# A change to a kernel

A Trainium2 kernel in Tile. Each change is traced through the code before it is run; then its result is given, and at the end why.

## The inputs

The reference program's inputs, by name, type and shape:

~~~text
x: float32 [2, 1024, 256]
ctx_1024: float32 [2, 77, 256]
mask_BxSxS2_ik1: int32 [2, 1024, 77]
L0_attn_Wq: float32 [256, 256]
L0_attn_Wk: float32 [256, 256]
L0_attn_Wv: float32 [256, 256]
L0_attn_rel_table: float32 [511, 16]
L0_attn_gamma: float32 [256]
L0_attn_beta: float32 [256]
L0_xattn_Wq: float32 [16, 256, 16]
L0_xattn_Wk: float32 [16, 256, 16]
L0_xattn_Wv: float32 [16, 256, 16]
L0_xattn_Wu: float32 [256, 256]
L0_xattn_bu: float32 [256]
L0_ffn_W1: float32 [8, 256, 1024]
L0_ffn_b1: float32 [8, 1024]
L0_ffn_W2: float32 [8, 1024, 256]
L0_ffn_b2: float32 [8, 256]
L0_ffn_gate_W: float32 [256, 8]
L0_ffn_shared_W: float32 [256, 256]
L0_ffn_shared_b: float32 [256]
L0_ffn_gamma: float32 [256]
L0_ffn_beta: float32 [256]
~~~

## The kernel

This version passes the check below. Parts that the changes do not touch are left out, as marked.

~~~python
from contextlib import ExitStack
import concourse.bass as bass
import concourse.tile as tile
from concourse import mybir
from concourse.masks import make_identity
from concourse._compat import with_exitstack
F32 = mybir.dt.float32
I32 = mybir.dt.int32
AF = mybir.ActivationFunctionType
ALU = mybir.AluOpType
AX = mybir.AxisListType
P = 128
B = 2
S = 1024
D = 256
H = 16
DH = 16
N = B * S
NT = N // P
QT = S // P
NG = 4
T2 = 77
E = 8
HID = 1024
NH = HID // P
LAG = 10
NP = (2 * N - E * P) // (2 * P)
NS = (2 * N + E * (P - 1)) // P
LEAST = 2 * N // P
NTE = NP + NS - 2 * NP
EB = N // P
FLAT = 510
M_TAB = 1016
@with_exitstack
def decoder_kernel(
# ... lines 36 to 52 left out
    f_b1: bass.AP,
    f_w2: bass.AP,
    f_b2: bass.AP,
    f_gate: bass.AP,
    f_sw: bass.AP,
# ... lines 58 to 61 left out
):
    nc = tc.nc
    const = ctx.enter_context(tc.tile_pool(name="const", bufs=1))
    small = ctx.enter_context(tc.tile_pool(name="small", bufs=4))
    work = ctx.enter_context(tc.tile_pool(name="work", bufs=2))
    psum = ExitStack()
    ctx.enter_context(psum)
    def banks(name, bufs):
        return psum.enter_context(tc.tile_pool(name=name, bufs=bufs, space=bass.MemoryType.PSUM))
    ring = banks("ring", 8)
    def one(name):
        return ring.tile([P, 512], F32, tag="one", name=name)
    by_dve, by_act = nc.vector.tensor_copy, nc.scalar.copy
    moments, tokens = {}, {}
    dram = ctx.enter_context(tc.tile_pool(name="dram", bufs=1, space=bass.MemoryType.DRAM))
    xnd = dram.tile([N, D], F32, name="xnd")
    pairs = dram.tile([2 * N, D], F32, name="pairs")
    xs = const.tile([P, NT, D], F32, name="xs")
    xf = x.rearrange("b s d -> (b s) d")
    outf = out.rearrange("b s d -> (b s) d")
    def load_x(c):
        nc.sync.dma_start(
            out=xs[:, 4 * c : 4 * c + 4, :],
            in_=xf[512 * c : 512 * c + 512, :].rearrange("(t p) d -> p t d", p=P),
        )
    def load_rows(src, name, cols, pool=const, eng=nc.scalar):
        t = pool.tile([P, 2, cols], F32, name=name)
        eng.dma_start(out=t, in_=src.rearrange("(kc p) f -> p kc f", p=P))
        return t
    def load_bcast(src, name, pool=const):
        t = pool.tile([P, D], F32, name=name)
        nc.sync.dma_start(out=t, in_=src.rearrange("(o d) -> o d", o=1).to_broadcast([P, D]))
        return t
    def load_heads(src, name, pool, eng):
        t = pool.tile([P, 2, H, DH], F32, name=name)
        for kc in range(2):
            eng.dma_start(
                out=t[:, kc, :, :], in_=src[:, kc * P : (kc + 1) * P, :].rearrange("h p k -> p h k")
            )
        return t.rearrange("p kc h k -> p kc (h k)")
    ident = const.tile([P, P], F32, name="ident")
    nhalf = const.tile([P, NT], F32, name="nhalf")
    xnT = const.tile([P, 2, N], F32, name="xnT")
    keep = ExitStack()
    kp = keep.enter_context(tc.tile_pool(name="keep", bufs=1))
    bias_o = kp.tile([P, B, QT, D], F32, name="bias_o")
    att = ExitStack()
    at1 = att.enter_context(tc.tile_pool(name="at1", bufs=1))
    at2 = att.enter_context(tc.tile_pool(name="at2", bufs=2))
    first = ExitStack()
    fst = first.enter_context(tc.tile_pool(name="fst", bufs=1))
    def norm_scale(mv, n, eps):
        r = small.tile([P, 4], F32, tag="rstd", name="rstd")
        nc.vector.tensor_scalar(r[:, :n], mv[:, :, 1], eps, None, ALU.add)
        nc.gpsimd.tensor_tensor(r[:, :n], r[:, :n], nhalf[:, :n], ALU.pow)
        return r
    def stats(src, n):
        st = small.tile([P, 4, 6], F32, tag="bnst", name="bnst")
        mv = small.tile([P, 4, 2], F32, tag="bnmv", name="bnmv")
        for t in range(n):
            nc.vector.bn_stats(st[:, t, :], src[:, t, :])
            nc.vector.bn_aggr(mv[:, t, :], st[:, t, :])
        return mv[:, :n, :]
    def measure(c, ts=range(4), src=None):
        if src is None:
            src = xs[:, 4 * c : 4 * c + 4, :]
        if c not in moments:
            moments[c] = (
                small.tile([P, 4, 6], F32, tag="bnst", name=f"bnst{c}"),
                small.tile([P, 4, 2], F32, tag="bnmv", name=f"bnmv{c}"),
            )
        st, mv = moments[c]
        for t in ts:
            nc.vector.bn_stats(st[:, t, :], src[:, t, :])
            nc.vector.bn_aggr(mv[:, t, :], st[:, t, :])
    def deviation(c, eps=1e-5):
        tokens[c] = norm_scale(moments[c][1], 4, eps)
    def offsets(c, live=None, dst=None):
        mv, r = moments.pop(c)[1], tokens[c]
        if live is not None:
            nc.vector.tensor_tensor(r[:, :4], r[:, :4], live, ALU.mult)
        off = small.tile([P, 4], F32, tag="off", name=f"off{c}")
        nc.vector.scalar_tensor_tensor(off, mv[:, :, 0], -1.0, r[:, :4], ALU.mult, ALU.mult)
        if dst is None:
            dst = work.tile([P, 4, D], F32, tag="xn", name="xn")
        tokens[c] = r, off, dst
    def scale(c, ts=range(4), src=None):
        r, off, xn = tokens[c]
        if src is None:
            src = xs[:, 4 * c : 4 * c + 4, :]
        for t in ts:
            nc.scalar.activation(
                xn[:, t, :], src[:, t, :], AF.Identity,
                bias=off[:, t : t + 1], scale=r[:, t : t + 1],
            )
    def turned(c, kc, copy):
        xn = tokens[c][2]
        pt = one("pxT")
        for t in range(4):
            nc.tensor.transpose(
                pt[:, t * P : (t + 1) * P], xn[:, t, kc * P : (kc + 1) * P], ident
            )
        copy(xnT[:, kc, 512 * c : 512 * c + 512], pt)
    def add_rows(c, row):
        src = xs[:, 4 * c : 4 * c + 4, :]
        nc.gpsimd.tensor_tensor(src, src, row.unsqueeze(1).to_broadcast([P, 4, D]), ALU.add)
    def affine_residual(o, dst, c, gamma, eps):
        mv = stats(o, 4)
        r = norm_scale(mv, 4, eps)
        for t in range(4):
            nc.vector.scalar_tensor_tensor(
                o[:, t, :], o[:, t, :], mv[:, t, 0:1], gamma, ALU.subtract, ALU.mult
            )
        for t in range(4):
            nc.vector.scalar_tensor_tensor(
                dst[:, t, :], o[:, t, :], r[:, t : t + 1], xs[:, 4 * c + t, :], ALU.mult, ALU.add
            )
    scrap = const.tile([P, 6048], F32, name="scrap")
    tab = scrap[:, :M_TAB]
    flat_of = at1.tile([P, 1], F32, name="flat_of")
    vaug = at1.tile([P, QT, H, 32, B], F32, name="vaug")
    own, extra, use = (
        [const.tile([P, 1], F32, name=f"{n}{i}") for i in range(2)] for n in ("own", "extra", "use")
    )
    shifts = [at1.tile([P, 4, NG, 32], F32, name=f"shift{i}") for i in range(2)]
    vx = const.tile([P, B, H, 2, DH], F32, name="vx")
    hsel = const.tile([P, 4], F32, name="hsel")
    wqk, raws = {}, {}
    ordered = tc.manual_schedule(
        engines={nc.tensor.engine, nc.vector.engine, nc.scalar.engine, nc.gpsimd.engine}
    )
    ordered.__enter__()
    make_identity(nc, ident)
    nc.gpsimd.memset(nhalf, -0.5)
    load_x(0)
    for name, src in (("wk", a_wk), ("wq", a_wq)):
        raws[name] = load_rows(src, f"{name}raw", D, fst)
    load_x(1)
    wv = load_rows(a_wv, "wv", D, fst, nc.sync)
    load_x(2)
    load_x(3)
    for a in range(8):
        nc.sync.dma_start(out=flat_of[16 * a : 16 * a + 16, :], in_=a_relT[:, FLAT : FLAT + 1])
    cx = fst.tile([P, B, D], F32, name="cx")
    for b in range(B):
        nc.sync.dma_start(out=cx[:T2, b, :], in_=context[b])
    cwk = load_heads(c_wk, "cwk", fst, nc.sync)
    cwv = load_heads(c_wv, "cwv", fst, nc.sync)
    mk = fst.tile([P, NT, T2], I32, name="mk")
    nc.sync.dma_start(out=mk, in_=mask.rearrange("b (t p) k -> p (b t) k", p=P))
    beta_a = load_bcast(a_beta, "beta_a")
    i32 = ident.rearrange("p (g r) -> p g r", r=32)
    for i in range(2):
        nc.vector.tensor_reduce(own[i], i32[:, :, DH * i : DH * i + DH], AX.XY, ALU.add)
# ... lines 216 to 233 left out
    def rest_of_loads():
        nc.vector.tensor_copy(tab[:, FLAT - 7 :], flat_of.to_broadcast([P, M_TAB - FLAT + 7]))
        for a in range(8):
            nc.sync.dma_start(
                out=tab[16 * a : 16 * a + 16, : FLAT + 1 - a], in_=a_relT[:, a : FLAT + 1]
            )
    def clear(kt):
        part = vaug[:, kt : kt + 2]
        for k in range(2):
            nc.gpsimd.memset(part[:, k, :, DH:, :], 0.0)
            nc.gpsimd.memset(part[:, k, :, DH, :], 1.0)
    def clear_rest():
        for m in shifts:
            nc.gpsimd.memset(m, 0.0)
        nc.gpsimd.memset(vx, 0.0)
    gamma_a = load_bcast(a_gamma, "gamma_a")
    bu = load_bcast(c_bu, "bu")
    fgw = const.tile([P, 2, E], F32, name="fgw")
    nc.sync.dma_start(out=fgw, in_=f_gate.rearrange("(kc p) f -> p kc f", p=P))
    cwq = load_heads(c_wq, "cwq", const, nc.sync)
    cwu = const.tile([P, 2, D], F32, name="cwu")
    nc.sync.dma_start(out=cwu, in_=c_wu.rearrange("(kc p) f -> p kc f", p=P))
    def scale_tokens(c):
        mv, r = moments.pop(c)[1], tokens[c]
        xn = work.tile([P, 4, D], F32, tag="xn", name="xn")
# ... lines 259 to 285 left out
    def add_values():
        nc.gpsimd.tensor_tensor(vsum, vaug[:, 0, :, 0:DH, :], vaug[:, 1, :, 0:DH, :], ALU.add)
        for kt in range(2, QT):
            nc.gpsimd.tensor_tensor(vsum, vsum, vaug[:, kt, :, 0:DH, :], ALU.add)
# ... lines 290 to 346 left out
    mb = const.tile([P, NT, T2], F32, name="mb")
    live = const.tile([P, NT], F32, name="live")
    cxT = fst.tile([P, 2, B, T2], F32, name="cxT")
    kbd = const.tile([P, 2, B, 4, T2], F32, name="kbd")
    def context_turn():
        pc = one("pc").rearrange("p (kc f) -> p kc f", kc=2)
        for kc in range(2):
            for b in range(B):
                nc.tensor.transpose(
                    pc[:, kc, b * T2 : (b + 1) * T2],
                    cx[:T2, b, kc * P : (kc + 1) * P],
                    ident[:T2, :T2],
                )
        nc.scalar.copy(cxT.rearrange("p kc b t -> p kc (b t)"), pc[:, :, : B * T2])
    def context_keys(G):
        pk = one("pk")
        for kc in range(2):
# ... lines 364 to 378 left out
        for kc in range(2):
# ... lines 380 to 391 left out
    def mask_bias():
        nc.gpsimd.tensor_scalar(mb, mk, 0, -1000000000.0, ALU.is_equal, ALU.mult)
    def find_live():
        nc.vector.tensor_reduce(live, mb, AX.X, ALU.max)
        nc.vector.tensor_scalar(live, live, 0.0, None, ALU.is_ge)
# ... lines 397 to 399 left out
    def project(w, name, j):
# ... lines 401 to 403 left out
        for kc in range(2):
# ... lines 405 to 416 left out
        for i in range(2):
            if j == 0:
                units[w, "k", i] = at2.tile([P, S], F32, tag=f"kT{i}", name=f"kT{i}_{w}")
# ... lines 420 to 424 left out
    def stream_a(n, hh):
        h, r = n // 8, n % 8
        b, g, qb = halves[h]
        if h not in largest:
            largest[h] = at2.tile([P, 4, 4, 2], F32, tag="mx", name=f"mx{h}", bufs=3)
        qt, kh = r // 2, r % 2
        s = one("sA")
        r0, q0 = 32 * hh, 512 * qb + P * qt
# ... lines 433 to 443 left out
    def find_shift(h):
        i = halves[h][1] % 2
        nc.vector.tensor_reduce(
            shifts[i][:, :, :, DH * (1 - i)], largest.pop(h), AX.X, ALU.max, negate=True
        )
    def shift_queries(h):
# ... lines 450 to 452 left out
        qh = at2.tile([P, 512], F32, tag="qB", name=f"qB{h}")
# ... lines 454 to 468 left out
    def stream_b(m, hh):
        h, kt = m // 8, m % 8
        b, g, qb = halves[h]
        r0 = 32 * hh
# ... lines 473 to 480 left out
        powers[m, hh] = atp.tile([P, 512], F32, tag="pt", name="pt")
        nc.scalar.activation(powers[m, hh], s, AF.Exp, scale=1.0 / 16.0)
    sums = {}
    def times_v(m, copy=by_act):
# ... lines 485 to 495 left out
        if kt == 0:
            sums[h] = atp.tile([P, 512], F32, tag="avs", name=f"avs{h}", bufs=2)
            copy(sums[h], av)
            return
        part = atp.tile([P, 512], F32, tag="part", name=f"part{m}", bufs=3)
        copy(part, av)
        nc.gpsimd.tensor_tensor(sums[h], sums[h], part, ALU.add)
    def collect(h):
        b, g, qb = halves[h]
        if (b, qb) not in outs:
            outs[b, qb] = kp.tile([P, 4, D], F32, tag="o", name=f"o{b}{qb}", bufs=2)
        o, avs = outs[b, qb], sums.pop(h)
        rs = small.tile([P, 4, 4], F32, tag="rs", name="rs")
# ... lines 509 to 527 left out
    acc = scrap[:, : NT * D].rearrange("p (t d) -> p t d", d=D)
    PTs, oTs = {}, {}
    def query(c, G, copy):
        pq = one("pq")
        for kc in range(2):
            nc.tensor.matmul(
                pq,
                lhsT=cwq[:, kc, P * G : P * G + P],
                rhs=xnT[:, kc, 512 * c : 512 * c + 512],
                start=(kc == 0),
                stop=(kc == 1),
            )
        copy(qxs[c % 2][:, G, :], pq)
# ... lines 541 to 556 left out
    def masked(i):
        st = sts[i % 4]
        off = mb[:, i, :].unsqueeze(1).to_broadcast([P, 4, T2])
        for k, s in enumerate(scored.pop(i)):
            nc.vector.tensor_tensor(
                st[:, 4 * k : 4 * k + 4, :], s.rearrange("p (j t) -> p j t", t=T2), off, ALU.add
            )
        maxima[i] = small.tile([P, H], F32, tag="cm", name="cm")
        nc.vector.tensor_reduce(maxima[i], st, AX.X, ALU.max)
    def less(i):
        st, cm = sts[i % 4], maxima.pop(i)
        nc.gpsimd.tensor_tensor(st, st, cm.unsqueeze(2).to_broadcast([P, H, T2]), ALU.subtract)
    def exps(i):
        nc.scalar.activation(sts[i % 4], sts[i % 4], AF.Exp)
    def sums_of(i):
        maxima[i] = small.tile([P, H], F32, tag="cs", name="cs")
        nc.vector.tensor_reduce(maxima[i], sts[i % 4], AX.X, ALU.add)
        nc.vector.reciprocal(maxima[i], maxima[i])
    def shares(i):
        st, cs = sts[i % 4], maxima.pop(i)
        nc.gpsimd.tensor_tensor(st, st, cs.unsqueeze(2).to_broadcast([P, H, T2]), ALU.mult)
    def turn(i):
        c, t = i // 4, i % 4
        if c not in PTs:
            PTs[c] = cr2.tile([P, H, 512], F32, tag="PT", name=f"PT{c}")
        st = sts[i % 4]
        for k in range(4):
            pp = one("ppT").rearrange("p (h f) -> p h f", f=P)
            for h in range(4):
                nc.tensor.transpose(pp[:T2, h, :], st[:, 4 * k + h, :], ident)
            nc.scalar.copy(PTs[c][:T2, 4 * k : 4 * k + 4, P * t : P * t + P], pp[:T2, :, :])
    def attend(c, G):
        b, PT = c // 2, PTs[c]
        if c not in oTs:
            oTs[c] = cr2.tile([P, 2, 512], F32, tag="oT", name=f"oT{c}")
# ... lines 592 to 616 left out
    def alive(c):
        return live[:, 4 * c : 4 * c + 4]
    def norm(c):
        scale(c)
        nc.sync.dma_start(
            out=xnd[512 * c : 512 * c + 512, :].rearrange("(t p) d -> p t d", p=P),
            in_=tokens[c][2],
        )
# ... lines 625 to 640 left out
    def choose(g):
        t0, t1 = groups[g]
        ts = slice(t0, t1)
        shape = [P, t1 - t0, E]
        lg = logits[:, ts, :]
        cand = cr1.tile([P, NT // 2, E], F32, tag="cand", name="cand")[:, : t1 - t0, :]
        for i in range(2):
            top, hot = tops[:, i, ts], hots[:, i, ts, :]
            best = cr1.tile([P, NT // 2], F32, tag="best", name="best")[:, : t1 - t0]
# ... lines 650 to 663 left out
    def earlier_than(g):
        t1 = groups[g][0]
        nc.vector.tensor_reduce(
            earlier, taken[:, :t1, :].rearrange("p t e -> p e t"), AX.X, ALU.add
        )
    def rank_of(g):
        t0, t1 = groups[g]
        n = t1 - t0
        prk = one("prk")[:, : n * E].rearrange("p (t e) -> p t e", e=E)
        parts = [(before, taken[:, t0:t1, :], 0)]
# ... lines 674 to 684 left out
    def place(g):
        t0, t1 = groups[g]
        prk = ranked.pop(g)
        n, ts = t1 - t0, slice(t0, t1)
        at = cr1.tile([P, NT // 2, E], F32, tag="at", name="at")[:, :n, :]
        nc.vector.tensor_tensor(at, prk, lane.unsqueeze(1).to_broadcast([P, n, E]), ALU.add)
        sel = cr1.tile([P, 2, NT // 2, E], F32, tag="sel", name="sel")[:, :, :n, :]
# ... lines 692 to 694 left out
        slot = cr1.tile([P, 2 * n], F32, tag=f"slot{n}", name="slot", bufs=2)
# ... lines 696 to 698 left out
        slot_i = cr1.tile([P, 2 * n], I32, tag=f"slot_i{n}", name="slot_i", bufs=2)
        part_i = cr1.tile([P, 2, 2 * n], I32, tag=f"part_i{n}", name="part_i", bufs=2)
        part = rt.tile([P, 2, 2 * n], F32, name=f"part{t0}")
# ... lines 702 to 706 left out
    def hots_of(c, i):
        part, t = placed[max(c - 1, 0)], 4 if c == 1 else 0
        if c not in hot:
            if c == 3:
                hot[c] = last_col, scrap[:, 4096:5120].rearrange("p (j f) -> p j f", j=8)
            else:
                hot[c] = tuple(cr1.tile([P, 8, P], F32, tag=n, name=n) for n in ("col", "row"))
# ... lines 714 to 727 left out
    def invert(c):
        col, row = hot[c]
        pin = inverted[c] = one("pin")[:, :P]
        for j in range(8):
            nc.tensor.matmul(
                pin, lhsT=col[:, j, :], rhs=row[:, j, :], start=(j == 0), stop=(j == 7)
            )
    def filled(c):
        if c == 0:
            nc.vector.tensor_copy(places, inverted[c])
        else:
            nc.vector.tensor_tensor(places, places, inverted[c], ALU.add)
# ... lines 740 to 795 left out
        def on(job, *args):
            return lambda: job(outs[divmod(c, 2)], *args)
        def half(o, u, other, op):
            o2 = o[:, 2 * u : 2 * u + 2, :]
            nc.gpsimd.tensor_tensor(*other(o2, u), op)
        def times_gamma(o2, u):
            return o2, o2, gamma_a.unsqueeze(1).to_broadcast([P, 2, D])
        def plus_x(o2, u):
            x2 = xs[:, 4 * c + 2 * u : 4 * c + 2 * u + 2, :]
            return x2, x2, o2
# ... lines 806 to 840 left out
    for n in range(steps + 1):
# ... lines 842 to 845 left out
        if n == 9:
            first.close()
            atp = att.enter_context(tc.tile_pool(name="atp", bufs=12))
# ... lines 849 to 864 left out
    def out_of(h):
        b, g, qb = halves[h]
        return 2 * b + qb, outs[b, qb]
    def o_stats(h):
        c, o = out_of(h)
        measure(("o", c), range(4), o)
    def o_dev(h):
        deviation(("o", out_of(h)[0]), 1e-3)
    def o_gamma(h):
        c, o = out_of(h)
        mv = moments.pop(("o", c))[1]
        for t in range(4):
            nc.vector.scalar_tensor_tensor(
                o[:, t, :], o[:, t, :], mv[:, t, 0:1], gamma_a, ALU.subtract, ALU.mult
            )
    def o_add(h):
        c, o = out_of(h)
        r = tokens.pop(("o", c))
        for t in range(4):
            x1 = xs[:, 4 * c + t, :]
            nc.vector.scalar_tensor_tensor(x1, o[:, t, :], r[:, t : t + 1], x1, ALU.mult, ALU.add)
    def exps_b(m):
        for stream, hh in turns:
            if stream == "b":
                stream_b(m, hh)
    by = by_act, by_dve
# ... lines 891 to 950 left out
    rt = ctx.enter_context(tc.tile_pool(name="rt", bufs=1))
    fsw = load_rows(f_sw, "fsw", D, rt, nc.sync)
    fsb = load_bcast(f_sb, "fsb", rt)
    b1 = rt.tile([E, HID], F32, name="b1")
    nc.sync.dma_start(out=b1, in_=f_b1)
    logits = rt.tile([P, NT, E], F32, name="logits")
    hots = rt.tile([P, 2, NT, E], F32, name="hots")
    tops = rt.tile([P, 2, NT], F32, name="tops")
    taken = rt.tile([P, NT, E], F32, name="taken")
    earlier = rt.tile([P, E], F32, name="earlier")
    places = rt.tile([P, P], F32, name="places")
    nta = rt.tile([P, 2, 4 + E], F32, name="nta")
    ntb = rt.tile([P, 2, 4 + E], F32, name="ntb")
    twos = rt.tile([P, 1 + E], F32, name="twos")
    share2 = rt.tile([P, E + 1], F32, name="share2")
    last_col = rt.tile([P, 8, P], F32, name="last_col")
    def number(name, pattern, base, mult, shape):
        i = rt.tile(shape, I32, name=f"{name}_i")
        f = rt.tile(shape, F32, name=name)
        def fill():
            nc.gpsimd.iota(i, pattern=pattern, base=base, channel_multiplier=mult)
            nc.gpsimd.tensor_copy(f, i)
        constants.append(fill)
        return f
    constants = []
    ones = rt.tile([P, P], F32, name="ones")
    before = rt.tile([P, P], F32, name="before")
    euler = rt.tile([P, NT], F32, name="euler")
    def triangle():
        nc.gpsimd.affine_select(
            out=before, in_=ones, compare_op=ALU.is_gt, fill=0.0, base=0,
            pattern=[[1, P]], channel_multiplier=-1,
        )
    def zeros():
        nc.gpsimd.memset(euler, 2.718281828459045)
        for t in (nta, ntb, twos, share2):
            nc.gpsimd.memset(t, 0.0)
    rank = number("rank", [[-1, E]], E, 0, [P, E])
    iota_p = number("iota_p", [[1, P]], 0, 0, [P, P])
    row_no = number("row_no", [[0, 1]], 0, 1, [P, 1])
    lane = number("lane", [[N, E]], 0, 0, [P, E])
    thresh = number("thresh", [[P, EB]], 0, 0, [P, EB])
    slot_no = number("slot_no", [[1, NS]], 0, 0, [P, NS])
    pair_no = number("pair_no", [[N, 2], [P, NT]], 1, 1, [P, 2, NT])
    constants += [lambda: nc.gpsimd.memset(ones, 1.0), triangle, zeros]
    crossing = ExitStack()
    cr2 = crossing.enter_context(tc.tile_pool(name="cr2", bufs=2))
    cr1 = crossing.enter_context(tc.tile_pool(name="cr1", bufs=2))
    sts.append(cr2.tile([P, H, T2], F32, name="st3", bufs=1))
    filled_to = rt.tile([P, E, EB], F32, name="filled_to")
    spare = rt.tile([P, 2, E], F32, name="spare")
    ends = rt.tile([P, E], F32, name="ends")
    past = rt.tile([P, NTE, E], F32, name="past")
    over = rt.tile([P, NTE, E], F32, name="over")
    skipped = rt.tile([P, NTE], F32, name="skipped")
    column = rt.tile([P, NS], F32, name="column")
    pick = rt.tile([P, NS], F32, name="pick")
    owner = rt.tile([P, NTE], F32, name="owner")
    owner_i = rt.tile([P, NTE], I32, name="owner_i")
    count_i = rt.tile([P, 1], I32, name="count_i")
    pair = rt.tile([P, NS], F32, name="pair")
    to_row = rt.tile([P, NS], I32, name="to_row")
    from_row = rt.tile([P, NS], I32, name="from_row")
    mine = rt.tile([E, NTE], F32, name="mine")
    b1s = rt.tile([P, NTE, NH], F32, name="b1s")
    held, weights = {}, {}
    def totals():
        pcn = held["pcn"] = one("pcn")[:, :E]
        for k, rhs in enumerate([earlier] + [taken[:, t, :] for t in range(*groups[2])]):
            nc.tensor.matmul(pcn, lhsT=ones, rhs=rhs, start=(k == 0), stop=(k == 4))
    def owners():
        nc.vector.tensor_tensor(
            filled_to,
            held["pcn"].unsqueeze(2).to_broadcast([P, E, EB]),
            thresh.unsqueeze(1).to_broadcast([P, E, EB]),
            ALU.is_gt,
        )
        nc.vector.tensor_reduce(nta[:, 0, 4:], filled_to, AX.X, ALU.add)
        nc.vector.tensor_reduce(nta[:, 1, 4:], filled_to[:, :, 1::2], AX.X, ALU.add)
        nc.vector.tensor_scalar(spare[:, 1, :], nta[:, 0, 4:], -1.0, float(EB), ALU.mult, ALU.add)
        src, dst = nta, ntb
        for k in (1, 2, 4):
# ... lines 1033 to 1036 left out
        nc.vector.tensor_scalar(
            twos[:, 1:], src[:, 1, 4:], 2.0, float(2 * NP), ALU.mult, ALU.min
        )
        nc.vector.tensor_tensor(ends, src[:, 0, 4:], twos[:, 1:], ALU.subtract)
        nc.vector.tensor_tensor(share2[:, :E], twos[:, 1:], twos[:, :E], ALU.subtract)
        for ts, to, no in (
            (slice(0, NP), twos[:, 1:], slot_no[:, 0 : 2 * NP : 2]),
            (slice(NP, NTE), ends, slot_no[:, : NTE - NP]),
        ):
            shape = [P, ts.stop - ts.start, E]
            nc.vector.tensor_tensor(
                past[:, ts, :],
                to.unsqueeze(1).to_broadcast(shape),
                no.unsqueeze(2).to_broadcast(shape),
                ALU.is_le,
            )
        nc.vector.tensor_reduce(owner, past, AX.X, ALU.add)
        nc.vector.tensor_scalar(owner, owner, float(E - 1), None, ALU.min)
        nc.vector.tensor_copy(owner_i, owner)
        nc.vector.tensor_scalar(
            spare[:, 0, :], share2[:, :E], -1.0, float(EB), ALU.mult, ALU.add
        )
        nc.vector.tensor_tensor(spare[:, 1, :], spare[:, 1, :], share2[:, 1:], ALU.add)
        for k, ts in enumerate((slice(0, NP), slice(NP, NTE))):
            nc.vector.tensor_tensor(
                over[:, ts, :],
                past[:, ts, :],
                spare[:, k, :].unsqueeze(1).to_broadcast([P, ts.stop - ts.start, E]),
                ALU.mult,
            )
        nc.vector.tensor_reduce(skipped, over, AX.X, ALU.add)
        nc.vector.tensor_tensor(
            column[:, : 2 * NP].rearrange("p (i k) -> p i k", k=2),
            slot_no[:, : 2 * NP].rearrange("p (i k) -> p i k", k=2),
            skipped[:, :NP].unsqueeze(2).to_broadcast([P, NP, 2]),
            ALU.add,
        )
# ... lines 1074 to 1076 left out
        )
        nc.vector.tensor_scalar(pick, column, row_no[:, 0:1], None, ALU.is_equal)
        nc.vector.tensor_copy(count_i, ends[:, E - 1 : E])
    def pick_columns():
        held["ppk"] = one("ppk")[:, :NS]
        nc.tensor.matmul(held["ppk"], lhsT=places, rhs=pick, start=True, stop=True)
    def rows():
        ppk = held["ppk"]
        nc.vector.tensor_scalar(pair, ppk, 0.0, float(2 * N + 1), ALU.is_equal, ALU.mult)
        nc.vector.scalar_tensor_tensor(pair, pair, -1.0, ppk, ALU.add, ALU.add)
        nc.vector.tensor_copy(to_row, pair)
        nc.vector.tensor_scalar(from_row, to_row, N - 1, None, ALU.bitwise_and)
    def biases():
        nc.vector.tensor_scalar(mine, owner[:E, :], row_no[:E, 0:1], None, ALU.is_equal)
        pb1 = one("pb1")[:, : NTE * NH].rearrange("p (i h) -> p i h", h=NH)
        for h in range(NH):
            nc.tensor.matmul(
                pb1[:, :, h], lhsT=b1[:, h * P : (h + 1) * P], rhs=mine, start=True, stop=True
            )
        nc.vector.tensor_copy(b1s, pb1)
    work_of.update(
        constant=lambda k: constants[k](),
        turn=turn,
        attend=attend,
        output=output,
        stats=lambda c, u: measure(c, (2 * u, 2 * u + 1)),
        dev=deviation,
        off=offsets,
        norm=norm,
        flip=lambda c, kc, e: turned(c, kc, by[e]),
# ... lines 1107 to 1120 left out
    )
    todo.pop(0)
    while todo[0] != "weights":
        name, *args = todo.pop(0).split(":")
        work_of[name](*map(int, args))
    crossing.close()
    wmoe = ctx.enter_context(tc.tile_pool(name="wmoe", bufs=1))
    w1s = [wmoe.tile([P, 2, HID], F32, name=f"w1_{k}") for k in range(3)]
    w2s = [wmoe.tile([P, NH, D], F32, name=f"w2_{k}") for k in range(3)]
    with tc.tile_pool(name="ff1", bufs=1) as ff1, ExitStack() as later:
        b2s = [ff1.tile([P, D], F32, name=f"b2_{k}") for k in range(3)]
        gamma_f = load_bcast(f_gamma, "gamma_f")
        beta_f = load_bcast(f_beta, "beta_f")
        def fetch_weights(i):
            e = nc.sync.value_load(owner_i[0:1, i : i + 1], min_val=0, max_val=E - 1)
            w1, w2, b2 = w1s[i % 3], w2s[i % 3], b2s[i % 3]
            nc.sync.dma_start(
                out=w1, in_=f_w1[bass.ds(e, 1)].rearrange("o (kc p) f -> p (o kc) f", p=P)
            )
            nc.sync.dma_start(
                out=w2, in_=f_w2[bass.ds(e, 1)].rearrange("o (hc p) f -> p (o hc) f", p=P)
            )
            nc.sync.dma_start(out=b2, in_=f_b2[bass.ds(e, 1)].to_broadcast([P, D]))
            return w1, (w2, b2)
        weights = {i: fetch_weights(i) for i in range(2)}
        for name, *args in (word.split(":") for word in todo[1:]):
            work_of[name](*map(int, args))
        ordered.__exit__(None, None, None)
        psum.close()
        ps2, ps1 = banks("ps2", 3), banks("ps1", 2)
        def big(name):
            return ps2.tile([P, 2, 512], F32, tag="big", name=name)
        def two(name):
            return ps1.tile([P, 512], F32, tag="one", name=name)
        wts = ff1.tile([P, 2, NT], F32, name="wts")
        def weigh():
            w0, w1 = wts[:, 0, :], wts[:, 1, :]
            nc.vector.tensor_tensor(w1, tops[:, 1, :], tops[:, 0, :], ALU.subtract)
            nc.gpsimd.tensor_tensor(w1, euler, w1, ALU.pow)
            nc.vector.tensor_scalar(w0, w1, 1.0, None, ALU.add)
            nc.vector.reciprocal(w0, w0)
            nc.vector.tensor_tensor(w1, w1, w0, ALU.mult)
        def finish_shared(c):
            a4 = acc[:, 4 * c : 4 * c + 4, :]
            nc.gpsimd.tensor_tensor(a4, a4, fsb.unsqueeze(1).to_broadcast([P, 4, D]), ALU.add)
            with tc.issue_after(hidden[c + 1].ins):
                nc.scalar.activation(a4, a4, AF.Gelu)
            nc.vector.tensor_scalar(a4, a4, 0.5, None, ALU.mult)
        ff2 = later.enter_context(tc.tile_pool(name="ff2", bufs=1))
        xgs = [ff2.tile([P, 2, D], F32, name=f"xg_{k}") for k in range(3)]
        xgTs = [ff2.tile([P, 2, 2 * P], F32, name=f"xgT_{k}") for k in range(2)]
        hTs = [ff2.tile([P, NH, 2 * P], F32, name=f"hT_{k}") for k in range(2)]
        ys = [ff2.tile([P, 2, D], F32, name=f"y_{k}") for k in range(2)]
        fetched, hidden = {}, {}
        def blocks(i):
            return [2 * i, 2 * i + 1] if i < NP else [NP + i]
        def fetch(i):
            w1, w2b2 = weights.pop(i) if i in weights else fetch_weights(i)
            xg = xgs[i % 3]
            for s, k in enumerate(blocks(i)):
                fetched[i] = nc.gpsimd.indirect_dma_start(
                    out=xg[:, s, :],
                    out_offset=None,
                    in_=xnd[:, :],
                    in_offset=bass.IndirectOffsetOnAxis(
                        ap=from_row[:, k : k + 1], axis=0
                    ),
                )
            return w1, w2b2, xg
        def first_layer(i, w1, xg):
            n = len(blocks(i))
            cols = n * P
            px = two("px")[:, : 2 * cols].rearrange("p (kc f) -> p kc f", kc=2)
            for kc in range(2):
                for s in range(n):
                    nc.tensor.transpose(
                        px[:, kc, s * P : (s + 1) * P], xg[:, s, kc * P : (kc + 1) * P], ident
                    )
            xgT, hT = xgTs[i % 2][:, :, :cols], hTs[i % 2][:, :, :cols]
            nc.vector.tensor_copy(xgT, px)
            group = 8 // n
            for hc in range(NH):
                if hc % group == 0:
                    ph = big("ph").rearrange("p a (h f) -> p (a h) f", f=cols)
                for kc in range(2):
                    nc.tensor.matmul(
                        ph[:, hc % group, :],
                        lhsT=w1[:, kc, hc * P : (hc + 1) * P],
                        rhs=xgT[:, kc, :],
                        start=(kc == 0),
                        stop=(kc == 1),
                    )
                hidden[i] = nc.scalar.activation(
                    hT[:, hc, :], ph[:, hc % group, :], AF.Gelu, bias=b1s[:, i, hc : hc + 1]
                )
            return hT
        def second_layer(i, w2b2, hT):
            w2, b2 = w2b2
            po = two("po2").rearrange("p (s f) -> p s f", s=2)
            y = ys[i % 2]
            n = len(blocks(i))
            for s in range(n):
                for hc in range(NH):
                    nc.tensor.matmul(
                        po[:, s, :],
                        lhsT=hT[:, hc, s * P : (s + 1) * P],
                        rhs=w2[:, hc, :],
                        start=(hc == 0),
                        stop=(hc == NH - 1),
                    )
            nc.vector.tensor_tensor(
                y[:, :n, :], po[:, :n, :], b2.unsqueeze(1).to_broadcast([P, n, D]), ALU.add
            )
            for s, k in enumerate(blocks(i)):
                nc.gpsimd.indirect_dma_start(
                    out=pairs[:, :],
                    out_offset=bass.IndirectOffsetOnAxis(ap=to_row[:, k : k + 1], axis=0),
                    in_=y[:, s, :],
                    in_offset=None,
                    bounds_check=2 * N - 1,
                    oob_is_err=False,
                )
        def tiles(todo, last, got, behind):
            for i in range(*todo):
                w1, w2, xg = got.pop(i)
                hT = first_layer(i, w1, xg)
                if behind is not None:
                    second_layer(*behind)
                if i + 2 < last:
                    got[i + 2] = fetch(i + 2)
                    if i in asides:
                        with tc.issue_after(fetched[i + 2].ins):
                            asides.pop(i)()
                behind = (i, w2, hT)
            return behind
        always = NP + LEAST - 2 * NP
        got = {0: fetch(0), 1: fetch(1)}
        asides = {9: weigh}
        for c in range(4):
            asides[1 + c] = lambda c=c: finish_shared(c)
            asides[5 + c] = lambda c=c: add_rows(c, beta_f)
        behind = tiles((0, 2), always + 2, got, None)
        behind = tiles((2, always), always + 2, got, behind)
        count = nc.values_load(count_i[0:1, 0:1], min_val=always - NP, max_val=NTE - NP)
        def rest(upto):
            second_layer(*tiles((always, upto), upto, dict(got), behind))
        with ExitStack() as otherwise:
            for upto in range(always + 2, NTE + 1):
                if upto == NTE:
                    rest(upto)
                else:
                    with tc.If(count <= upto - NP) as cmp:
                        rest(upto)
                    otherwise.enter_context(cmp.Else())
        land = [w.rearrange("p a f -> p (a f)") for w in w1s + w2s]
        yts = {}
        for c in range(4):
            for i in range(2):
                yt = land[c][:, 4 * D * i : 4 * D * (i + 1)].rearrange("p (t d) -> p t d", d=D)
                r0 = N * i + 512 * c
                (nc.sync, nc.scalar)[i].dma_start(
                    out=yt, in_=pairs[r0 : r0 + 512, :].rearrange("(t p) d -> p t d", p=P)
                )
                yts[c, i] = yt
        for c in range(4):
            a4 = acc[:, 4 * c : 4 * c + 4, :]
            for t in range(4):
                for i in range(2):
                    nc.vector.scalar_tensor_tensor(
                        a4[:, t, :], yts[c, i][:, t, :], wts[:, i, 4 * c + t : 4 * c + t + 1],
                        a4[:, t, :], ALU.mult, ALU.add,
                    )
            if c == 3:
                affine_residual(a4, a4, c, gamma_f, 1e-5)
            else:
                mv = stats(a4, 4)
                r = norm_scale(mv, 4, 1e-5)
                off = small.tile([P, 4], F32, tag="off", name="off")
                nc.vector.scalar_tensor_tensor(
                    off, mv[:, :, 0], -1.0, r[:, :4], ALU.mult, ALU.mult
                )
                for t in range(4):
                    nc.scalar.activation(
                        a4[:, t, :], a4[:, t, :], AF.Identity,
                        bias=off[:, t : t + 1], scale=r[:, t : t + 1],
                    )
                nc.gpsimd.tensor_tensor(
                    a4, a4, gamma_f.unsqueeze(1).to_broadcast([P, 4, D]), ALU.mult
                )
                nc.gpsimd.tensor_tensor(a4, a4, xs[:, 4 * c : 4 * c + 4, :], ALU.add)
            nc.sync.dma_start(
                out=outf[512 * c : 512 * c + 512, :].rearrange("(t p) d -> p t d", p=P), in_=a4
            )
_INS = [
    "x", "ctx_1024", "mask_BxSxS2_ik1", "L0_attn_Wq", "L0_attn_Wk", "L0_attn_Wv",
    "L0_attn_rel_table", "L0_attn_gamma", "L0_attn_beta", "L0_xattn_Wq", "L0_xattn_Wk",
# ... lines 1317 to 1320 left out
def kernel(**inputs):
# ... lines 1322 to 1325 left out
    from concourse.bass_utils import run_bass_kernel_spmd as _run
    nc = _bacc.Bacc("TRN2", target_bir_lowering=False, num_devices=1)
    arrays, args = {}, []
    for name in _INS:
# ... lines 1330 to 1334 left out
        args.append(
            nc.dram_tensor(
# ... lines 1337 to 1339 left out
    args.append(nc.dram_tensor("out_0_dram", (B, S, D), F32, kind="ExternalOutput").ap())
    with _tile.TileContext(nc) as tc:
        decoder_kernel(tc, *args)
    r = _run(nc, [arrays], core_ids=[0])
    return r.results[0]["out_0_dram"]
~~~

## The check

Each version is built for the chip and then run in the instruction-level simulator with its race detector on. The run must end, and the outputs must be finite and agree with the reference within bounds. A version can fail by a data race, a semaphore race, a deadlock, NaN or inf, wrong values, a read of memory that it has not written, or a refusal by the build. The simulator fills memory that was never written with NaN and refuses most reads of bytes that still belong to an earlier tile. Tile gives a tile its slot at its first write; tiles of one tag take their slots in the order in which the code first writes them, while other ready work may be reordered; a deadlock over slots is found when the kernel is built.

## Change 1, to the kernel above

~~~diff
--- before.py
+++ after.py
@@ -75,6 +75,7 @@
     moments, tokens = {}, {}
     dram = ctx.enter_context(tc.tile_pool(name="dram", bufs=1, space=bass.MemoryType.DRAM))
     xnd = dram.tile([N, D], F32, name="xnd")
+    landed = dram.tile([1, 2, 1], F32, name="landed")
     pairs = dram.tile([2 * N, D], F32, name="pairs")
     xs = const.tile([P, NT, D], F32, name="xs")
     xf = x.rearrange("b s d -> (b s) d")
@@ -176,7 +177,7 @@
             nc.vector.scalar_tensor_tensor(
                 dst[:, t, :], o[:, t, :], r[:, t : t + 1], xs[:, 4 * c + t, :], ALU.mult, ALU.add
             )
-    scrap = const.tile([P, 6048], F32, name="scrap")
+    scrap = const.tile([P, 6144], F32, name="scrap")
     tab = scrap[:, :M_TAB]
     flat_of = at1.tile([P, 1], F32, name="flat_of")
     vaug = at1.tile([P, QT, H, 32, B], F32, name="vaug")
@@ -991,7 +992,7 @@
     lane = number("lane", [[N, E]], 0, 0, [P, E])
     thresh = number("thresh", [[P, EB]], 0, 0, [P, EB])
     slot_no = number("slot_no", [[1, NS]], 0, 0, [P, NS])
-    pair_no = number("pair_no", [[N, 2], [P, NT]], 1, 1, [P, 2, NT])
+    pair_no = number("pair_no", [[N, 2], [P, NT]], 2 * N, 1, [P, 2, NT])
     constants += [lambda: nc.gpsimd.memset(ones, 1.0), triangle, zeros]
     crossing = ExitStack()
     cr2 = crossing.enter_context(tc.tile_pool(name="cr2", bufs=2))
@@ -1008,7 +1009,7 @@
     owner = rt.tile([P, NTE], F32, name="owner")
     owner_i = rt.tile([P, NTE], I32, name="owner_i")
     count_i = rt.tile([P, 1], I32, name="count_i")
-    pair = rt.tile([P, NS], F32, name="pair")
+    pair = rt.tile([P, NS], I32, name="pair")
     to_row = rt.tile([P, NS], I32, name="to_row")
     from_row = rt.tile([P, NS], I32, name="from_row")
     mine = rt.tile([E, NTE], F32, name="mine")
@@ -1081,11 +1082,9 @@
         held["ppk"] = one("ppk")[:, :NS]
         nc.tensor.matmul(held["ppk"], lhsT=places, rhs=pick, start=True, stop=True)
     def rows():
-        ppk = held["ppk"]
-        nc.vector.tensor_scalar(pair, ppk, 0.0, float(2 * N + 1), ALU.is_equal, ALU.mult)
-        nc.vector.scalar_tensor_tensor(pair, pair, -1.0, ppk, ALU.add, ALU.add)
-        nc.vector.tensor_copy(to_row, pair)
-        nc.vector.tensor_scalar(from_row, to_row, N - 1, None, ALU.bitwise_and)
+        nc.vector.tensor_copy(pair, held["ppk"])
+        nc.vector.tensor_scalar(from_row, pair, N - 1, None, ALU.bitwise_and)
+        nc.vector.tensor_scalar(to_row, pair, 2 * N, None, ALU.bitwise_xor)
     def biases():
         nc.vector.tensor_scalar(mine, owner[:E, :], row_no[:E, 0:1], None, ALU.is_equal)
         pb1 = one("pb1")[:, : NTE * NH].rearrange("p (i h) -> p i h", h=NH)
@@ -1127,22 +1126,30 @@
     wmoe = ctx.enter_context(tc.tile_pool(name="wmoe", bufs=1))
     w1s = [wmoe.tile([P, 2, HID], F32, name=f"w1_{k}") for k in range(3)]
     w2s = [wmoe.tile([P, NH, D], F32, name=f"w2_{k}") for k in range(3)]
+    spot = xnT.rearrange("p kc n -> p (kc n)")
+    w1s.append(spot[:, :N].rearrange("p (kc f) -> p kc f", kc=2))
+    w2s.append(spot[:, N:].rearrange("p (hc f) -> p hc f", hc=NH))
     with tc.tile_pool(name="ff1", bufs=1) as ff1, ExitStack() as later:
-        b2s = [ff1.tile([P, D], F32, name=f"b2_{k}") for k in range(3)]
+        b2s = [ff1.tile([P, D], F32, name=f"b2_{k}") for k in range(4)]
         gamma_f = load_bcast(f_gamma, "gamma_f")
         beta_f = load_bcast(f_beta, "beta_f")
-        def fetch_weights(i):
+        def fetch_weights(i, parts=2):
             e = nc.sync.value_load(owner_i[0:1, i : i + 1], min_val=0, max_val=E - 1)
-            w1, w2, b2 = w1s[i % 3], w2s[i % 3], b2s[i % 3]
+            w1, w2, b2 = w1s[i % 4], w2s[i % 4], b2s[i % 4]
             nc.sync.dma_start(
                 out=w1, in_=f_w1[bass.ds(e, 1)].rearrange("o (kc p) f -> p (o kc) f", p=P)
             )
-            nc.sync.dma_start(
-                out=w2, in_=f_w2[bass.ds(e, 1)].rearrange("o (hc p) f -> p (o hc) f", p=P)
-            )
-            nc.sync.dma_start(out=b2, in_=f_b2[bass.ds(e, 1)].to_broadcast([P, D]))
+            def second():
+                nc.sync.dma_start(
+                    out=w2, in_=f_w2[bass.ds(e, 1)].rearrange("o (hc p) f -> p (o hc) f", p=P)
+                )
+                nc.sync.dma_start(out=b2, in_=f_b2[bass.ds(e, 1)].to_broadcast([P, D]))
+            if parts == 1:
+                return w1, (w2, b2), second
+            second()
             return w1, (w2, b2)
-        weights = {i: fetch_weights(i) for i in range(2)}
+        *first_set, second_of_0 = fetch_weights(0, 1)
+        weights = {0: tuple(first_set)}
         for name, *args in (word.split(":") for word in todo[1:]):
             work_of[name](*map(int, args))
         ordered.__exit__(None, None, None)
@@ -1166,6 +1173,24 @@
             with tc.issue_after(hidden[c + 1].ins):
                 nc.scalar.activation(a4, a4, AF.Gelu)
             nc.vector.tensor_scalar(a4, a4, 0.5, None, ALU.mult)
+        diag = [
+            scrap[:, NT * D :].rearrange("p (t f) -> p t f", f=P),
+            [
+                work.tile([P, 8, P], F32, tag="xn", name=f"diag{k}")[:, t, :]
+                for k in range(2)
+                for t in range(8)
+            ],
+        ]
+        def weight(i, t):
+            return diag[0][:, t, :] if i == 0 else diag[1][t]
+        made = []
+        def spread(c):
+            made[:] = [None]
+            for t in range(4 * c, 4 * c + 4):
+                for i in range(2):
+                    made[0] = nc.vector.tensor_scalar(
+                        weight(i, t), ident, wts[:, i, t : t + 1], None, ALU.mult
+                    )
         ff2 = later.enter_context(tc.tile_pool(name="ff2", bufs=1))
         xgs = [ff2.tile([P, 2, D], F32, name=f"xg_{k}") for k in range(3)]
         xgTs = [ff2.tile([P, 2, 2 * P], F32, name=f"xgT_{k}") for k in range(2)]
@@ -1175,7 +1200,6 @@
         def blocks(i):
             return [2 * i, 2 * i + 1] if i < NP else [NP + i]
         def fetch(i):
-            w1, w2b2 = weights.pop(i) if i in weights else fetch_weights(i)
             xg = xgs[i % 3]
             for s, k in enumerate(blocks(i)):
                 fetched[i] = nc.gpsimd.indirect_dma_start(
@@ -1186,7 +1210,7 @@
                         ap=from_row[:, k : k + 1], axis=0
                     ),
                 )
-            return w1, w2b2, xg
+            return xg
         def first_layer(i, w1, xg):
             n = len(blocks(i))
             cols = n * P
@@ -1197,7 +1221,11 @@
                         px[:, kc, s * P : (s + 1) * P], xg[:, s, kc * P : (kc + 1) * P], ident
                     )
             xgT, hT = xgTs[i % 2][:, :, :cols], hTs[i % 2][:, :, :cols]
-            nc.vector.tensor_copy(xgT, px)
+            if made:
+                with tc.issue_after(made.pop().ins):
+                    nc.vector.tensor_copy(xgT, px)
+            else:
+                nc.vector.tensor_copy(xgT, px)
             group = 8 // n
             for hc in range(NH):
                 if hc % group == 0:
@@ -1242,10 +1270,12 @@
                 )
         def tiles(todo, last, got, behind):
             for i in range(*todo):
-                w1, w2, xg = got.pop(i)
-                hT = first_layer(i, w1, xg)
+                w1, w2 = weights[i]
+                hT = first_layer(i, w1, got.pop(i))
                 if behind is not None:
                     second_layer(*behind)
+                if i + 3 < last:
+                    weights[i + 3] = fetch_weights(i + 3)
                 if i + 2 < last:
                     got[i + 2] = fetch(i + 2)
                     if i in asides:
@@ -1254,16 +1284,28 @@
                 behind = (i, w2, hT)
             return behind
         always = NP + LEAST - 2 * NP
-        got = {0: fetch(0), 1: fetch(1)}
+        got = {0: fetch(0)}
+        gate_in = nc.sync.dma_start(out=landed, in_=xgs[0][0:1, :, 0:1])
+        got[1] = fetch(1)
+        with tc.issue_after(gate_in.ins):
+            second_of_0()
+            weights[1] = fetch_weights(1)
+            weights[2] = fetch_weights(2)
         asides = {9: weigh}
         for c in range(4):
             asides[1 + c] = lambda c=c: finish_shared(c)
             asides[5 + c] = lambda c=c: add_rows(c, beta_f)
+            asides[10 + c] = lambda c=c: spread(c)
         behind = tiles((0, 2), always + 2, got, None)
         behind = tiles((2, always), always + 2, got, behind)
         count = nc.values_load(count_i[0:1, 0:1], min_val=always - NP, max_val=NTE - NP)
         def rest(upto):
+            kept = dict(weights)
+            if always + 2 < upto:
+                weights[always + 2] = fetch_weights(always + 2)
             second_layer(*tiles((always, upto), upto, dict(got), behind))
+            weights.clear()
+            weights.update(kept)
         with ExitStack() as otherwise:
             for upto in range(always + 2, NTE + 1):
                 if upto == NTE:
@@ -1272,45 +1314,105 @@
                     with tc.If(count <= upto - NP) as cmp:
                         rest(upto)
                     otherwise.enter_context(cmp.Else())
-        land = [w.rearrange("p a f -> p (a f)") for w in w1s + w2s]
-        yts = {}
-        for c in range(4):
-            for i in range(2):
-                yt = land[c][:, 4 * D * i : 4 * D * (i + 1)].rearrange("p (t d) -> p t d", d=D)
-                r0 = N * i + 512 * c
-                (nc.sync, nc.scalar)[i].dma_start(
-                    out=yt, in_=pairs[r0 : r0 + 512, :].rearrange("(t p) d -> p t d", p=P)
-                )
-                yts[c, i] = yt
-        for c in range(4):
-            a4 = acc[:, 4 * c : 4 * c + 4, :]
-            for t in range(4):
+        summed, yts, stats_of, offs = {}, {}, {}, {}
+        engines = {nc.tensor.engine, nc.vector.engine, nc.scalar.engine, nc.gpsimd.engine}
+        with ExitStack():
+            for c in range(4):
+                halves_of = big("sum") if c < 3 else None
+                for u in range(2):
+                    summed[c, u] = halves_of[:, u, :] if c < 3 else two("sum")
+            for c in range(4):
                 for i in range(2):
-                    nc.vector.scalar_tensor_tensor(
-                        a4[:, t, :], yts[c, i][:, t, :], wts[:, i, 4 * c + t : 4 * c + t + 1],
-                        a4[:, t, :], ALU.mult, ALU.add,
+                    yt = w1s[c][:, i, :].rearrange("p (t d) -> p t d", d=D)
+                    r0 = N * i + 512 * c
+                    (nc.sync, nc.scalar)[i].dma_start(
+                        out=yt, in_=pairs[r0 : r0 + 512, :].rearrange("(t p) d -> p t d", p=P)
                     )
-            if c == 3:
-                affine_residual(a4, a4, c, gamma_f, 1e-5)
-            else:
-                mv = stats(a4, 4)
-                r = norm_scale(mv, 4, 1e-5)
-                off = small.tile([P, 4], F32, tag="off", name="off")
+                    yts[c, i] = yt
+            def rows_of(c, u):
+                return acc[:, 4 * c + 2 * u : 4 * c + 2 * u + 2, :].rearrange("p t d -> p (t d)")
+            def add_up(c):
+                for u in range(2):
+                    for t in range(2):
+                        for i in range(2):
+                            nc.tensor.matmul(
+                                summed[c, u][:, D * t : D * t + D],
+                                lhsT=weight(i, 4 * c + 2 * u + t), rhs=yts[c, i][:, 2 * u + t, :],
+                                start=(c < 2 and i == 0), stop=(i == 1 and (c < 2 or t == 1)),
+                            )
+            def add_shared(c):
+                for u in range(2):
+                    rows_u = rows_of(c, u)
+                    nc.vector.tensor_tensor(rows_u, rows_u, summed[c, u], ALU.add)
+            def source(c, t):
+                if c < 2:
+                    return acc[:, 4 * c + t, :]
+                return summed[c, t // 2][:, D * (t % 2) : D * (t % 2) + D]
+            def measured(c):
+                st = small.tile([P, 4, 6], F32, tag="bnst", name="bnst")
+                mv = small.tile([P, 4, 2], F32, tag="bnmv", name="bnmv")
+                for t in range(4):
+                    nc.vector.bn_stats(st[:, t, :], source(c, t))
+                    nc.vector.bn_aggr(mv[:, t, :], st[:, t, :])
+                stats_of[c] = mv, norm_scale(mv, 4, 1e-5)
+            def shifted_by(c):
+                mv, r = stats_of[c]
+                off = offs[c] = small.tile([P, 4], F32, tag="off", name="off")
                 nc.vector.scalar_tensor_tensor(
                     off, mv[:, :, 0], -1.0, r[:, :4], ALU.mult, ALU.mult
                 )
                 for t in range(4):
                     nc.scalar.activation(
-                        a4[:, t, :], a4[:, t, :], AF.Identity,
+                        acc[:, 4 * c + t, :], source(c, t), AF.Identity,
                         bias=off[:, t : t + 1], scale=r[:, t : t + 1],
                     )
-                nc.gpsimd.tensor_tensor(
-                    a4, a4, gamma_f.unsqueeze(1).to_broadcast([P, 4, D]), ALU.mult
-                )
-                nc.gpsimd.tensor_tensor(a4, a4, xs[:, 4 * c : 4 * c + 4, :], ALU.add)
-            nc.sync.dma_start(
-                out=outf[512 * c : 512 * c + 512, :].rearrange("(t p) d -> p t d", p=P), in_=a4
-            )
+            def put(c, ts=slice(0, 4)):
+                t0, t1 = 4 * c + ts.start, 4 * c + ts.stop
+                nc.sync.dma_start(
+                    out=outf[P * t0 : P * t1, :].rearrange("(t p) d -> p t d", p=P),
+                    in_=acc[:, t0:t1, :],
+                )
+            def times_gamma_f(c, eng):
+                a4 = acc[:, 4 * c : 4 * c + 4, :]
+                eng.tensor_tensor(a4, a4, gamma_f.unsqueeze(1).to_broadcast([P, 4, D]), ALU.mult)
+            def plus_tokens(c):
+                a4 = acc[:, 4 * c : 4 * c + 4, :]
+                nc.vector.tensor_tensor(a4, a4, xs[:, 4 * c : 4 * c + 4, :], ALU.add)
+                put(c)
+            for c in (2, 3):
+                for u in range(2):
+                    nc.tensor.matmul(
+                        summed[c, u], lhsT=ident, rhs=rows_of(c, u), start=True, stop=False
+                    )
+            for c in range(4):
+                add_up(c)
+            add_shared(0)
+            measured(0)
+            add_shared(1)
+            shifted_by(0)
+            measured(1)
+            times_gamma_f(0, nc.gpsimd)
+            measured(2)
+            shifted_by(1)
+            plus_tokens(0)
+            times_gamma_f(1, nc.gpsimd)
+            measured(3)
+            shifted_by(2)
+            mv, r = stats_of[3]
+            for t in range(4):
+                nc.vector.scalar_tensor_tensor(
+                    acc[:, 12 + t, :], source(3, t), mv[:, t, 0:1], gamma_f, ALU.subtract, ALU.mult
+                )
+            plus_tokens(1)
+            times_gamma_f(2, nc.vector)
+            plus_tokens(2)
+            for t in range(4):
+                nc.vector.scalar_tensor_tensor(
+                    acc[:, 12 + t, :], acc[:, 12 + t, :], r[:, t : t + 1], xs[:, 12 + t, :],
+                    ALU.mult, ALU.add,
+                )
+                if t % 2:
+                    put(3, slice(t - 1, t + 1))
 _INS = [
     "x", "ctx_1024", "mask_BxSxS2_ik1", "L0_attn_Wq", "L0_attn_Wk", "L0_attn_Wv",
     "L0_attn_rel_table", "L0_attn_gamma", "L0_attn_beta", "L0_xattn_Wq", "L0_xattn_Wk",
~~~

### Trace

1. The diff in order.
 - `landed`: a new DRAM tile [1, 2, 1].
 - `scrap` grows from 6048 to 6144 columns.
 - `pair_no` base goes from 1 to 2 * N.
 - `pair` becomes I32, and `rows` becomes copy, AND, XOR.
 - A fourth weight set is placed in `xnT`; `b2s` gets a fourth tile; `fetch_weights` rotates over 4 and can split in two.
 - `diag`, `weight`, `made` and `spread`: scaled identities in `scrap` and in `work` under tag "xn", which has bufs=2.
 - `fetch` loses its weights; `first_layer` gets an `issue_after` on `made`; `tiles` loads weights three tiles ahead.
 - A gating DMA goes into `landed`; asides 10 to 13 are `spread`; `rest` saves and restores `weights`.
 - The tail becomes matmuls into three "big" and two "one" PSUM tiles, followed by a reordered norm.

2. Constants. N = 2048, NT = 16, NP = 3072 // 256 = 12, NS = 5112 // 128 = 39, LEAST = 32, NTE = 12 + 39 - 24 = 27, always = 12 + 32 - 24 = 20. `scrap[:, NT * D :]` is 6144 - 4096 = 2048 columns, which is 16 blocks of 128, so `diag[0]` has a block for t = 0..15. With the old 6048 it would not have divided. `hots_of` uses scrap columns 4096:5120 for c == 3; it comes earlier in the code and goes through the same tile, so the dependency is tracked.

3. Does `rows` still give the same indices? Before, an occupied slot held pair + 1, and `rows` subtracted 1; an empty slot gave 4097 - 1 = 4096. Now an occupied slot holds 4096 + pair, at most 8191, which is exact in fp32, and an empty one holds 0. `bitwise_and` with 2047 gives the token row, and 0 for an empty slot. `bitwise_xor` with 4096 gives pair when occupied and 4096 when empty, which is past `bounds_check=2 * N - 1` and so is dropped. The copy converts fp32 PSUM to I32 SBUF, and the bit operations are I32 to I32. The part of `hots_of` that applies `pair_no` is left out; on the printed lines the encoding closes.

4. Are the weights present at every use? `weights[0]` is set before the loop, with `second_of_0()` later and before the first `second_layer`; 1 and 2 follow the gate. Trip i = 0 loads 3, a middle trip i = 10 loads 13, and i = 18 loads 21 (18 + 3 < 22), while i = 19 loads none. In `rest(22)` tiles 20 and 21 are present. In `rest(27)`, 22 is loaded first, then i = 20 loads 23 and i = 23 loads 26. The restore from `kept` keeps the Else branches from seeing a sibling's entries. The load of i + 3 lands in slot (i + 3) % 4 = (i - 1) % 4, and `second_layer(*behind)` for i - 1 is issued just before it. This closes.

5. `xnT` as the fourth weight slot: `spot[:, :N]` is 2048 columns, viewed as 2 x 1024, and the second half as 8 x 256. Both match the other w1 and w2 shapes. `xnT` is one `const` tile, so its earlier matmul reads are ordered against the new DMA writes by tile history. `landed` receives [1, 2, 1] from `xgs[0][0:1, :, 0:1]`, the same shape, written by both gathers of `fetch(0)` because `blocks(0)` has two entries.

6. Now `diag[1]`. The element of the comprehension is `work.tile([P, 8, P], F32, tag="xn", name=f"diag{k}")[:, t, :]`, with `for k in range(2)` and `for t in range(8)` after it. How often is `work.tile` called? The whole element is evaluated once per (k, t), so 16 times. The name suggests two buffers of eight blocks, but 16 separate tiles are made, each used for only one of its eight blocks. All carry tag "xn".

7. `work` is `tc.tile_pool(name="work", bufs=2)`, so 16 tiles share two slots. A tile gets its slot at its first write and gives it up only after all its accessors. The earlier "xn" tiles from `offsets` are read by activation outputs, transposes and the `xnd` store, all earlier in the code, so both slots can come free before `spread(0)`.

8. Run `spread(0)`, called at i = 10 through `asides[10]`, by hand. t = 0, i = 1 writes `diag[1][0]`: slot one. t = 1, i = 1 writes `diag[1][1]`: slot two. t = 2, i = 1 writes `diag[1][2]`: a third tile of a two-slot tag. It needs `diag[1][0]` or `diag[1][1]` released.

9. Who reads `diag[1][0]` last? `add_up(0)`: `lhsT=weight(i, 4 * c + 2 * u + t), rhs=yts[c, i][:, 2 * u + t, :]` at c = u = t = 0, i = 1. That matmul needs `yts[0, 1]`, which a DMA loads from `pairs[2048:2560]`. Rows of `pairs` come from the scatters in every `second_layer`, including tiles 11 to 19 and those of `rest`. The DMA reads DRAM tile `pairs` after those writes, so it waits for all of them.

10. Could the blocked write simply be postponed past those layers, since other ready work may be reordered? `made[0]` is the last `tensor_scalar` of `spread(0)`, the write of `weight(1, 3)`, a fourth tile, equally without a slot. At i = 11, `first_layer` does `with tc.issue_after(made.pop().ins): nc.vector.tensor_copy(xgT, px)`. That copy, on the same engine, must come after the slotless write. The matmuls of tile 11 read `xgT`, its scatter follows them, and `add_up(0)` follows that scatter.

11. The cycle is closed: write of `diag[1][3]` -> release of an earlier diag tile -> `add_up(0)` matmul -> load of `yts` -> scatter of tile 11 into `pairs` -> `xgT` copy of tile 11 -> write of `diag[1][3]`. Without the edge, perhaps the If blocks would stand in the way too: they are scheduled as units, and their scatters also precede `add_up(0)`. No runtime value breaks it.

12. Remaining places. Three "big" tiles of two banks and two "one" tiles make 8 banks, the pools' full 3 x 2 + 2. For c >= 2 the identity matmul with start=True covers the whole 512 columns and later ones add. For c < 2 the t = 1 start clears the bank's bits only after t = 0 has finished both matmuls; the Trainium skill's PSUM page says that clearing affects bits, not data, so t = 0 keeps its sum. Operands are legal: GpSimd touches only SBUF in `times_gamma_f`, and each VectorE instruction has at most one PSUM input. SBUF grows by 384 bytes for `scrap` and 1 KiB for `b2s`, small beside what the tail holds, and no total can be formed.

13. Weighing. The only fault found is the 16 tiles over two slots of "xn", and it holds on every schedule because its cycle runs through an explicit edge. It is met when slots are assigned, at build, before any simulated data could be wrong. The forecast is a deadlock over slots: the third `diag` tile of `spread(0)` never obtains its memory.

Verdict before the run: it deadlocks (chance of passing: 4 in 100).

### Result

The version deadlocked.

~~~text
DeadlockException: Deadlock detected!
Tile diag0_7238 (needed by I-8116, InstTensorScalarPtr from kernel.py::1191) is waiting for a slot of tag 'xn' of pool 'work' (bufs=2); all of that tag's slots are held by diag0_7236, diag0_7237.
If the tiles on a line above must be live at the same time, raise bufs= for their tag or give some of them another tag.
  line 1443, in kernel: with _tile.TileContext(nc) as tc:
~~~

## Trying a fix

Step 6 found it. The message's `diag0_7236` and `diag0_7237` hold both slots of `xn` (`bufs=2`) while `diag0_7238` waits: three tiles named for `k` = 0. A repair must call `work.tile` once per `k`, so that eight blocks share each tile.

~~~diff
--- before.py
+++ after.py
@@ -1177,6 +1177,8 @@
             scrap[:, NT * D :].rearrange("p (t f) -> p t f", f=P),
             [
-                work.tile([P, 8, P], F32, tag="xn", name=f"diag{k}")[:, t, :]
-                for k in range(2)
+                d[:, t, :]
+                for d in [
+                    work.tile([P, 8, P], F32, tag="xn", name=f"diag{k}") for k in range(2)
+                ]
                 for t in range(8)
             ],
~~~

Two tiles of 1024 columns, the size of the earlier `xn` tiles, fit the two slots, and no later printed line asks for that tag. `spread` can then write all 16 blocks and keep them for `add_up`, so the cycle through the `xgT` copy opens. The tail with its PSUM sums, the gate through `landed` and the new index code may still hide a fault, as may left-out lines, but their printed parts close. Chance of passing: 88 in 100.

The patched version passed the check.

The run confirms that two tiles for 16 blocks cure the slot deadlock; the patched version was not run on a chip. It adds no order and keeps the whole change. The try's "must call `work.tile` once per `k`" is too strict: one tile in `ff1` holding all 16 blocks would also leave the tag, if SBUF has the room, which the printed lines do not settle. The tail and index code passed only together, so no hunk there is proven alone.

## Why change 1 failed

The deciding rule is that tiles sharing a tag share its `bufs` slots and that a tile takes its slot at its first write. It comes from the stated check and the message.

In the starting kernel the printed "xn" tiles are read by the transposes and the `xnd` store. On the printed lines neither reader waits for the first write of a later tile of the tag, so two slots were enough.

On a chip. The build stops while the instructions are being ordered, so no program exists and nothing reaches a chip.

The trace in hindsight. Step 6 decided it by counting 16 calls; steps 8 to 11 hold on the printed lines as far as the cycle goes. Step 7 has a false clause: it has the earlier "xn" tiles "read by activation outputs", but the activation in `scale` writes them. The verdict does not rest on it.

One statement lacks support. Step 11's "the If blocks would stand in the way too" guesses how Tile moves work past a block; it was not needed.

Step 3 leaned in part on `hots_of`, part of which is left out. The patched version's values agreed with the reference, which supports the new encoding as a whole.

To carry over. When a change calls `tile()` inside a comprehension or a loop, count the calls against `bufs` for that tag, then follow the last reader of the first tile to see whether it depends on a later tile's first write.
